# A change to a kernel

A Trainium2 kernel in raw Bass. Each change is traced through the code before it is run; then its result is given, and at the end why.

## The inputs

From the reference program:

~~~python
kernel_name = 'mk_adj_preln_d2_adj_r2_ae43e3'
~~~

The reference program's inputs, by name, type and shape:

~~~text
x: float32 [32, 256, 256]
adj: float32 [256, 256]
L0_gnn_weight: float32 [256, 256]
L0_gnn_bias: float32 [256]
L1_gnn_Wq: float32 [256, 256]
L1_gnn_bq: float32 [256]
L1_gnn_Wk: float32 [256, 256]
L1_gnn_bk: float32 [256]
L1_gnn_Wv: float32 [256, 256]
L1_gnn_bv: float32 [256]
L1_gnn_Wo: float32 [256, 256]
L1_gnn_bo: float32 [256]
~~~

## The kernel

This version passes the check below. Parts that the changes do not touch are left out, as marked.

~~~python
import math
from contextlib import ExitStack
import concourse.bass as bass
from concourse import mybir
class Batch:
    def __init__(self, u):
        self.u = u
    def plus(self, d):
        return Batch(self.u + d)
    def slot(self, ring):
        return self.u % ring
    def index(self):
        return self.u
    def count(self, per, k):
        return self.u * per + k
    def turn(self, ring, per, k):
        return self.u // ring * per + k
def wait(eng, sem, value):
    if isinstance(value, int) and value <= 0:
        return
    eng.wait_ge(sem, value)
def gnn_attention_kernel(nc, x, adj, w0, b0, wq, bq, wk, bk, wv, bv, wo, bo, out):
    f32, f32r = mybir.dt.float32, mybir.dt.float32r
    ALU = mybir.AluOpType
    ACT = mybir.ActivationFunctionType
    B, N, D = x.shape
    P = 128
    C = N // P
    K = D // P
    H = 8
    HD = D // H
    G = 2
    HG = H // G
    J = HG
    S_BANKS = 3
    LAST = B - 1
    SCALE = -1.0 / math.sqrt(HD)
    FAR = 1.0e9
    EPS = 1e-5
    BIG = 3.0e38
    HI, LO = 0, 1
    with ExitStack() as ctx:
        def sb(name, shape, dt=f32):
            return ctx.enter_context(nc.sbuf_tensor(name, shape, dt))
        def sem(name):
            return ctx.enter_context(nc.semaphore(name))
# ... lines 47 to 50 left out
        adj_nat = sb("adj_nat", [P, C, N])
        adj_f = sb("adj_f", [P, C, N])
        far = sb("far", [P, C, N])
        w_in = sb("w_in", [P, 5, K, D])
        wp = sb("wp", [P, 2, K, G, J * HD])
        adj_t = sb("adj_t", [P, 2, C, N], f32r)
        w0_s = sb("w0_s", [P, 2, K, D], f32r)
        wq_s = sb("wq_s", [P, 2, K, D], f32r)
        wk_s = sb("wk_s", [P, 2, K, D], f32r)
        wv_s = sb("wv_s", [P, 2, K, D], f32r)
        wo_s = sb("wo_s", [P, 2, K, D], f32r)
        b0_bc = sb("b0_bc", [P, D])
        c_bc = sb("c_bc", [P, D])
        bo_bc = sb("bo_bc", [P, D])
        bv_col = sb("bv_col", [P, K])
        bq_col = sb("bq_col", [P, G])
        bqs = sb("bqs", [P, G])
        bk_col = sb("bk_col", [P, G])
        xt = sb("xt", [P, 4, C, D])
        xb = sb("xb", [P, 2, C, D])
        st = [sb(f"st{n}", [P, C, 6]) for n in range(2)]
        mv = [sb(f"mv{n}", [P, C, 2]) for n in range(2)]
        ve = [sb(f"ve{n}", [P, 2, C]) for n in range(2)]
        rs = [sb(f"rs{n}", [P, C]) for n in range(2)]
        nb = [sb(f"nb{n}", [P, C]) for n in range(2)]
        h0 = sb("h0", [P, C, D])
        h0_s = sb("h0_s", [P, 2, C, D], f32r)
        yt = sb("yt", [P, K, N])
        yt_s = sb("yt_s", [P, 2, K, N], f32r)
        x1 = sb("x1", [P, C, D])
        x1c = sb("x1c", [P, 4, C, D])
        h1 = sb("h1", [P, C, D])
        h1t = sb("h1t", [P, K, N])
        h1t_s = sb("h1t_s", [P, 2, K, N], f32r)
        qk_f = sb("qk_f", [P, 2, G * N])
        qk_s = sb("qk_s", [P, 2, 2, 2, G * N], f32r)
        qk_st = sb("qk_st", [P, 2, 2, J, G * N], f32r)
        v_sb = sb("v_sb", [P, 4, C, D])
        probs = sb("probs", [P, 4, C, N])
        nmax = sb("nmax", [P, 2, H, C])
        zsum = sb("zsum", [P, 2, H, C])
        zinv = sb("zinv", [P, P])
        probs_t = sb("probs_t", [P, 2, H, C, N])
        zt = sb("zt", [P, G, N])
        attn = sb("attn", [P, G, N])
        attn_s = sb("attn_s", [P, 2, G, N], f32r)
        x2 = sb("x2", [P, 2, C, D])
        s_ps = [ctx.enter_context(nc.psum_tensor(f"s_ps{n}", [P, C, N], f32)) for n in range(S_BANKS)]
        pt_ps = [ctx.enter_context(nc.psum_tensor(f"pt_ps{n}", [P, C, N], f32)) for n in range(2)]
        o_ps = ctx.enter_context(nc.psum_tensor("o_ps", [P, G, N], f32))
        d_ps = [ctx.enter_context(nc.psum_tensor(f"d_ps{n}", [P, 2, N], f32)) for n in range(2)]
        wait_carrier = sem("wait_carrier")
        adj_in, w0_in, b0_in, qk_w_in, vo_w_in, bv_in, bias_in = map(
            sem, ("adj_in", "w0_in", "b0_in", "qk_w_in", "vo_w_in", "bv_in", "bias_in"))
        ident_zero, ident_ready = sem("ident_zero"), sem("ident_ready")
        adjt_mm, adjt_full, adjt_hi, adjt_ready = map(sem, ("adjt_mm", "adjt_full", "adjt_hi", "adjt_ready"))
        bqs_ready, w0_hi, w0_ready = map(sem, ("bqs_ready", "w0_hi", "w0_ready"))
        far_step, far_ready = sem("far_step"), sem("far_ready")
        wp_ready, w_hi, w_ready, c_mm, c_ready = map(sem, ("wp_ready", "w_hi", "w_ready", "c_mm", "c_ready"))
        x_in = [sem(f"x_in{n}") for n in range(4)]
        st_done = [sem("st0_done"), sem("st1_done")]
        mv_done = [sem("mv0_done"), sem("mv1_done")]
        ve_done = [sem("ve0_done"), sem("ve1_done")]
        rs_done = [sem("rs0_done"), sem("rs1_done")]
        nb_done = [sem("nb0_done"), sem("nb1_done")]
        xb_ready, h0_f, h0_hi, h0_lo = map(sem, ("xb_ready", "h0_f", "h0_hi", "h0_lo"))
        yt_mm, yt_f, yt_hi, yt_lo = map(sem, ("yt_mm", "yt_f", "yt_hi", "yt_lo"))
        out0_mm, x1_ready = sem("out0_mm"), sem("x1_ready")
        h1_ready, x1c_ready = sem("h1_ready"), sem("x1c_ready")
        h1t_mm, h1t_f, h1t_hi, h1t_lo = map(sem, ("h1t_mm", "h1t_f", "h1t_hi", "h1t_lo"))
        qk_proj = [sem("q_proj"), sem("k_proj")]
        qk_full = [sem("q_full"), sem("k_full")]
        qk_hi = [sem("q_hi"), sem("k_hi")]
        qk_lo = [sem("q_lo"), sem("k_lo")]
        v_mm, v_ready = sem("v_mm"), sem("v_ready")
        stacked = [[sem(f"stacked{p}_{j}") for j in range(J)] for p in range(2)]
        qk_mm, min_ready, exp_ready, pt_mm = map(sem, ("qk_mm", "min_ready", "exp_ready", "pt_mm"))
        pt_out = [sem("pt_out0"), sem("pt_out1")]
        pv_mm, zinv_ready, zt_mm, zt_ready = map(
            sem, ("pv_mm", "zinv_ready", "zt_mm", "zt_ready"))
        attn_f, attn_hi, attn_lo = sem("attn_f"), sem("attn_hi"), sem("attn_lo")
        out1_mm, x2_ready = sem("out1_mm"), sem("x2_ready")
        stored = [sem("stored0"), sem("stored1")]
        rows = lambda ap: ap.rearrange("(p c) d -> p c d", c=C)
        feat = lambda ap: ap.rearrange("(k p) n -> p k n", p=P)
        BIAS_LOADS = 1 + 2 * J
        def steps(step):
            for n in range(0, B - 2):
                step(Batch(n), n)
        def has(n, d):
            return n is None or 0 <= n + d <= LAST
        def ahead(b, h):
            return (b, h, 0) if h < H else (b.plus(1), h - H, 1)
        block = ctx.enter_context(nc.Block())
        @block.sync
        def _(sp):
            def load(dst, src, arrived, short=False):
                sp.dma_start(dst, src, allow_slow_non_contiguous=short).then_inc(arrived, 16)
            def load_x(b):
                sp.dma_start(xt[:, b.slot(4), :, :], rows(x[b.index(), :, :])).then_inc(x_in[b.slot(4)], 16)
            load_x(Batch(0))
            load(w_in[:, 0, :, :], feat(w0), w0_in)
            load(b0_bc[:, :], b0.partition_broadcast(P), b0_in)
# ... lines 154 to 161 left out
            for j in range(J):
                for col, src in ((bq_col, bq), (bk_col, bk)):
                    load(col[HD * j:HD * (j + 1), :],
                         src[2 * HD * j:2 * HD * (j + 1)].rearrange("(g d) -> d g", g=G), bias_in, short=True)
            def store(b):
                wait(sp, x2_ready, b.count(1, 1))
                sp.dma_start(rows(out[b.index(), :, :]), x2[:, b.slot(2), :, :]).then_inc(stored[b.slot(2)], 16)
            def stack(b):
                p = b.slot(2)
                wait(sp, qk_lo[1], b.count(1, 1))
                for j in range(J):
                    for r in range(4):
                        src = qk_s[HD * j:HD * (j + 1), p, :, :, :].rearrange("p t s n -> p (t s) n")
                        q_part, k_part = r % 2, 2 + r // 2
                        sp.dma_start(
                            qk_st[HD * r:HD * (r + 1), p, :, j, :].bitcast(f32),
                            src[:, q_part:k_part + 1:k_part - q_part, :].bitcast(f32),
                        ).then_inc(stacked[p][j], 16)
            def fill():
                load_x(Batch(3))
                sp.wait_ge(h0_lo, 1)
                sp.wait_ge(xb_ready, 1)
                load_x(Batch(4))
                for u in range(2):
                    stack(Batch(u))
            def step(b, n):
                if has(n, -2):
                    store(b.plus(-2))
                if has(n, 5):
                    nxt = b.plus(5)
                    wait(sp, h0_lo, nxt.count(1, -3))
                    if n is not None and n <= 2:
                        wait(sp, xb_ready, nxt.count(1, -3))
                    load_x(nxt)
                if has(n, 2):
                    stack(b.plus(2))
            def store_chunk(b, c):
                wait(sp, x2_ready, b.count(1, 1 + c))
                sp.dma_start(rows(out[b.index(), :, :])[:, c, :], x2[:, b.slot(2), c, :]).then_inc(
                    stored[b.slot(2)], 16)
            def drain():
                for u in range(B - 4, LAST):
                    store(Batch(u))
                for c in range(C):
                    store_chunk(Batch(LAST), c)
# ... lines 207 to 212 left out
        def _(pool):
# ... lines 214 to 222 left out
            def rest(dst, full, hi, done):
                nc.gpsimd.tensor_tensor(dst, full, hi.bitcast(f32), ALU.subtract).then_inc(done, 1)
            def factors(b, m, used):
                wait(pool, mv_done[m], b.count(1, 1))
                nc.gpsimd.tensor_tensor(ve[m][:, 1, :], mv[m][:, :, 0], minus_one[:, :], ALU.mult)
                nc.gpsimd.tensor_tensor(ve[m][:, 0, :], mv[m][:, :, 1], eps[:, :], ALU.add).then_inc(
                    ve_done[m], 1)
                wait(pool, used, b.count(1, 0))
                wait(pool, ve_done[m], b.count(1, 1))
                nc.gpsimd.tensor_tensor(rs[m][:, :], ve[m][:, 0, :], neghalf[:, :], ALU.pow).then_inc(
                    rs_done[m], 1)
                wait(pool, rs_done[m], b.count(1, 1))
                nc.gpsimd.tensor_tensor(nb[m][:, :], ve[m][:, 1, :], rs[m][:, :], ALU.mult).then_inc(
                    nb_done[m], 1)
            def add_b0(b):
                wait(pool, x_in[b.slot(4)], b.turn(4, 16, 16))
                wait(pool, x1_ready, b.count(1, -1))
                bc = b0_bc[:, :].unsqueeze(1).broadcast_to([P, C, D])
                nc.gpsimd.tensor_tensor(xb[:, b.slot(2), :, :], xt[:, b.slot(4), :, :], bc,
                                        ALU.add).then_inc(xb_ready, 1)
            def add_c(b):
                wait(pool, x1_ready, b.count(1, 1))
                wait(pool, x2_ready, b.count(1, -3))
                bc = c_bc[:, :].unsqueeze(1).broadcast_to([P, C, D])
                nc.gpsimd.tensor_tensor(x1c[:, b.slot(4), :, :], x1[:, :, :], bc,
                                        ALU.add).then_inc(x1c_ready, 1)
            def low_part(b, parts, full, hi_ready, used, done):
                wait(pool, hi_ready, b.count(1, 1))
                wait(pool, used, b.count(1, 0))
                rest(parts[:, LO], full[:, :, :], parts[:, HI], done)
            def qk_low_part(b, t):
                wait(pool, qk_hi[t], b.count(1, 1))
                r = b.slot(2)
                rest(qk_s[:, r, t, LO, :], qk_f[:, t, :], qk_s[:, r, t, HI, :], qk_lo[t])
            def weight_low_part(m):
                pool.wait_ge(w_hi, m + 1)
                parts, full = ((wq_s, wp[:, 0].rearrange("p k g n -> p k (g n)")),
                               (wk_s, wp[:, 1].rearrange("p k g n -> p k (g n)")),
                               (wv_s, w_in[:, 3]), (wo_s, w_in[:, 4]))[m]
                rest(parts[:, LO], full, parts[:, HI], w_ready)
            def fill():
                first = [Batch(u) for u in range(4)]
                factors(first[0], 0, h0_f)
                pool.wait_ge(b0_in, 16)
                add_b0(first[0])
                factors(first[1], 0, h0_f)
                add_b0(first[1])
                factors(first[2], 0, h0_f)
                weight_low_part(0)
                weight_low_part(1)
                factors(first[0], 1, h1_ready)
                pool.wait_ge(c_ready, 1)
                add_c(first[0])
                weight_low_part(2)
                add_b0(first[2])
                weight_low_part(3)
                factors(first[1], 1, h1_ready)
                add_c(first[1])
                factors(first[3], 0, h0_f)
                factors(first[2], 1, h1_ready)
                add_b0(first[3])
            def step(b, n):
# ... lines 285 to 292 left out
                if has(n, -1):
                    low_part(b.plus(-1), attn_s, attn, attn_hi, out1_mm, attn_lo)
                if has(n, 2):
                    qk_low_part(b.plus(2), 0)
# ... lines 297 to 302 left out
            def drain():
                for u in (LAST - 2, LAST - 1):
                    low_part(Batch(u), attn_s, attn, attn_hi, out1_mm, attn_lo)
            fill()
            steps(step)
            drain()
        @block.vector
        def _(dve):
            def split_constant(parts, full, hi_done, done):
                nc.vector.tensor_copy(parts[:, HI], full).then_inc(hi_done, 1)
                dve.wait_ge(hi_done, 1)
                nc.vector.tensor_tensor(parts[:, LO], full, parts[:, HI].bitcast(f32),
                                        ALU.subtract).then_inc(done, 1)
            def setup_adj():
                dve.wait_ge(adjt_mm, 1)
                nc.vector.tensor_copy(adj_f[:, :, :], pt_ps[0][:, :, :]).then_inc(adjt_full, 1)
                dve.wait_ge(adjt_full, 1)
                split_constant(adj_t, adj_f[:, :, :], adjt_hi, adjt_ready)
            def setup_w0():
                dve.wait_ge(w0_in, 16)
                split_constant(w0_s, w_in[:, 0], w0_hi, w0_ready)
            def setup_biases():
                dve.wait_ge(bias_in, 16 * BIAS_LOADS)
                nc.vector.tensor_scalar(bqs[:, :], bq_col[:, :], SCALE, None, ALU.mult).then_inc(bqs_ready, 1)
                dve.wait_ge(c_mm, 1)
                nc.vector.tensor_tensor(c_bc[:, :], pt_ps[1][:, 0, :], bo_bc[:, :], ALU.add).then_inc(c_ready, 1)
            def setup_far():
                by_chunk = adj_nat[:, :, :].rearrange("p c (k d) -> p c d k", d=C)
                for c in range(C):
                    nc.vector.tensor_scalar(far[:, c, :].rearrange("p (d k) -> p d k", d=C),
                                            by_chunk[:, c, :, :], -1.0, 1.0, ALU.mult,
                                            ALU.add).then_inc(far_step, 1)
                dve.wait_ge(far_step, C)
                nc.vector.tensor_scalar(far[:, :, :], far[:, :, :], FAR, None, ALU.mult).then_inc(far_ready, 1)
                dve.wait_ge(far_ready, 1)
            def high_part(b, parts, full, f_ready, used, done):
                wait(dve, f_ready, b.count(1, 1))
                wait(dve, used, b.count(1, 0))
                nc.vector.tensor_copy(parts[:, HI], full[:, :, :]).then_inc(done, 1)
            def split(b, parts, full, f_ready, used, hi_ready, lo_ready):
                high_part(b, parts, full, f_ready, used, hi_ready)
                wait(dve, hi_ready, b.count(1, 1))
                nc.vector.tensor_tensor(parts[:, LO], full[:, :, :], parts[:, HI].bitcast(f32),
                                        ALU.subtract).then_inc(lo_ready, 1)
            def qk_high_part(b, t):
                r = b.slot(2)
                wait(dve, qk_full[t], b.count(1, 1))
                for j in range(J):
                    wait(dve, stacked[r][j], b.turn(2, 64, 0))
                nc.vector.tensor_copy(qk_s[:, r, t, HI, :], qk_f[:, t, :]).then_inc(qk_hi[t], 1)
            def qk_split(b, t):
                qk_high_part(b, t)
                r = b.slot(2)
                wait(dve, qk_hi[t], b.count(1, 1))
                nc.vector.tensor_tensor(qk_s[:, r, t, LO, :], qk_f[:, t, :], qk_s[:, r, t, HI, :].bitcast(f32),
                                        ALU.subtract).then_inc(qk_lo[t], 1)
            def stats(b, src, m):
                for c in range(C):
                    last = nc.vector.bn_stats(st[m][:, c, :], src[:, c, :])
                last.then_inc(st_done[m], 1)
                wait(dve, st_done[m], b.count(1, 1))
                wait(dve, nb_done[m], b.count(1, 0))
                dve.sem_inc(wait_carrier)
                for c in range(C):
                    last = nc.vector.bn_aggr(mv[m][:, c, :], st[m][:, c, :])
                last.then_inc(mv_done[m], 1)
            def stats_x(b):
                wait(dve, x_in[b.slot(4)], b.turn(4, 16, 16))
                stats(b, xt[:, b.slot(4), :, :], 0)
            def graph_residual(b):
                wait(dve, out0_mm, b.count(1, 1))
                wait(dve, xb_ready, b.count(1, 1))
                wait(dve, x1c_ready, b.count(1, 0))
                wait(dve, h1_ready, b.count(1, 0))
                nc.vector.tensor_tensor(x1[:, :, :], d_ps[0][:, :, :], xb[:, b.slot(2), :, :],
                                        ALU.add).then_inc(x1_ready, 1)
            def stats_x1(b):
                wait(dve, x1_ready, b.count(1, 1))
                dve.sem_inc(wait_carrier)
                stats(b, x1, 1)
            def attention_residual(b):
                wait(dve, out1_mm, b.count(1, 1))
                wait(dve, x1c_ready, b.count(1, 1))
                wait(dve, stored[b.slot(2)], b.turn(2, 16, 0))
                nc.vector.tensor_tensor(x2[:, b.slot(2), :, :], d_ps[1][:, :, :],
                                        x1c[:, b.slot(4), :, :], ALU.add).then_inc(x2_ready, 1)
            def find_min(b, n, h):
                b, h, d = ahead(b, h)
                if has(n, d):
                    wait(dve, qk_mm, b.count(H, h + 1))
                    dve.sem_inc(wait_carrier)
                    bank = s_ps[h % S_BANKS]
                    for c in range(C):
                        last = nc.vector.tensor_tensor_reduce(
                            bank[:, c, :], bank[:, c, :], far[:, c, :], 1.0, BIG, ALU.add, ALU.min,
                            nmax[:, b.slot(2), h, c:c + 1])
                    last.then_inc(min_ready, 1)
            def move_probs(b, h):
                wait(dve, pt_mm, b.count(H, h + 1))
                wait(dve, pv_mm, b.count(1, -1))
                nc.vector.tensor_copy(probs_t[:, b.slot(2), h, :, :], pt_ps[h % 2][:, :, :]).then_inc(pt_out[h % 2], 1)
            def invert_sums(b):
                wait(dve, exp_ready, b.count(H, H))
                wait(dve, zt_mm, b.count(1, 0))
                nc.vector.reciprocal(
                    zinv[:, :].rearrange("p (j e) -> p j e", j=J)[:, :, 0:G * C].rearrange(
                        "p j (g c) -> p j g c", g=G),
                    zsum[:, b.slot(2), :, :].rearrange("p (g j) c -> p j g c", g=G)).then_inc(zinv_ready, 1)
            def spread_sums(b):
                wait(dve, zt_mm, b.count(1, 1))
                wait(dve, attn_f, b.count(1, 0))
                for g in range(G):
                    for c in range(C):
                        last = nc.vector.stream_shuffle(zt[:, g, P * c:P * (c + 1)], d_ps[0][:, 0, 0:P],
                                                        mask=[C * g + c] * HD)
                last.then_inc(zt_ready, 1)
            def invert_half(b, g):
                wait(dve, exp_ready, b.count(H, HG * (g + 1)))
                wait(dve, zt_mm, b.count(1, g))
                nc.vector.reciprocal(
                    zinv[:, :].rearrange("p (j e) -> p j e", j=J)[:, :, C * g:C * (g + 1)],
                    zsum[:, b.slot(2), HG * g:HG * (g + 1), :]).then_inc(zinv_ready, 1)
            def spread_half(b, g):
                wait(dve, zt_mm, b.count(1, 1 + g))
                wait(dve, attn_f, b.count(1, g))
                for c in range(C):
                    last = nc.vector.stream_shuffle(zt[:, g, P * c:P * (c + 1)], d_ps[0][:, 0, 0:P],
                                                    mask=[C * g + c] * HD)
                last.then_inc(zt_ready, 1)
            def normalise_half(b, g):
                wait(dve, zt_ready, b.count(1, 1 + g))
                wait(dve, pv_mm, b.count(1, 1 + g))
                wait(dve, attn_lo, b.count(1, g))
                nc.vector.tensor_tensor(attn[:, g, :], o_ps[:, g, :], zt[:, g, :], ALU.mult).then_inc(attn_f, 1)
            def split_half(b, g):
                wait(dve, attn_f, b.count(1, 1 + g))
                wait(dve, out1_mm, b.count(1, 0))
                nc.vector.tensor_copy(attn_s[:, HI, g, :], attn[:, g, :]).then_inc(attn_hi, 1)
                wait(dve, attn_hi, b.count(1, 1 + g))
                nc.vector.tensor_tensor(attn_s[:, LO, g, :], attn[:, g, :], attn_s[:, HI, g, :].bitcast(f32),
                                        ALU.subtract).then_inc(attn_lo, 1)
            def residual_chunk(b, c):
                wait(dve, out1_mm, b.count(1, 1 + c))
                wait(dve, x1c_ready, b.count(1, 1))
                wait(dve, stored[b.slot(2)], b.turn(2, 16, 0))
                nc.vector.tensor_tensor(x2[:, b.slot(2), c, :], s_ps[c][:, 0, :],
                                        x1c[:, b.slot(4), c, :], ALU.add).then_inc(x2_ready, 1)
            def normalise(b):
                wait(dve, zt_ready, b.count(1, 1))
                wait(dve, pv_mm, b.count(1, 1))
                wait(dve, attn_lo, b.count(1, 0))
                nc.vector.tensor_tensor(attn[:, :, :], o_ps[:, :, :], zt[:, :, :], ALU.mult).then_inc(attn_f, 1)
            def fill():
                first = [Batch(u) for u in range(4)]
                stats_x(first[0])
                setup_adj()
                split(first[0], h0_s, h0, h0_f, yt_mm, h0_hi, h0_lo)
                stats_x(first[1])
                setup_w0()
                stats_x(first[2])
                split(first[0], yt_s, yt, yt_f, out0_mm, yt_hi, yt_lo)
                split(first[1], h0_s, h0, h0_f, yt_mm, h0_hi, h0_lo)
                setup_biases()
                graph_residual(first[0])
                stats_x1(first[0])
                split(first[1], yt_s, yt, yt_f, out0_mm, yt_hi, yt_lo)
                split(first[2], h0_s, h0, h0_f, yt_mm, h0_hi, h0_lo)
                graph_residual(first[1])
                split(first[0], h1t_s, h1t, h1t_f, v_mm, h1t_hi, h1t_lo)
                stats_x1(first[1])
                split(first[2], yt_s, yt, yt_f, out0_mm, yt_hi, yt_lo)
                qk_split(first[0], 0)
                qk_split(first[0], 1)
                stats_x(first[3])
                graph_residual(first[2])
                split(first[1], h1t_s, h1t, h1t_f, v_mm, h1t_hi, h1t_lo)
                stats_x1(first[2])
                split(first[3], h0_s, h0, h0_f, yt_mm, h0_hi, h0_lo)
                setup_far()
                find_min(first[0], 0, 0)
                qk_split(first[1], 0)
                find_min(first[0], 0, 1)
                qk_split(first[1], 1)
            def step(b, n):
                for h in range(H):
                    if h == 4:
                        move_probs(b, 3)
                    find_min(b, n, h + 2)
                    if h == 0 and has(n, 4):
                        stats_x(b.plus(4))
                    if h == 1 and has(n, 3):
                        high_part(b.plus(3), yt_s, yt, yt_f, out0_mm, yt_hi)
                    if h == 1 and has(n, 2):
# ... lines 496 to 498 left out
                    if h == 5 and has(n, -1):
                        normalise(b.plus(-1))
                        high_part(b.plus(-1), attn_s, attn, attn_f, out1_mm, attn_hi)
                    if h == 5 and has(n, 2):
                        qk_high_part(b.plus(2), 0)
# ... lines 504 to 507 left out
                        move_probs(b, 6)
                    if h == 6 and has(n, 4):
                        high_part(b.plus(4), h0_s, h0, h0_f, yt_mm, h0_hi)
                    if h == 7:
                        move_probs(b, 7)
                    if h == 7 and has(n, 2):
                        qk_high_part(b.plus(2), 1)
                    if h == 7:
                        invert_sums(b)
                    if h == 7 and has(n, -1) and n < B - 3:
                        attention_residual(b.plus(-1))
            def drain():
                o, b, z = Batch(LAST - 2), Batch(LAST - 1), Batch(LAST)
                find_min(b, LAST - 1, 2)
                attention_residual(o.plus(-1))
                find_min(b, LAST - 1, 3)
                move_probs(b, 1)
                find_min(b, LAST - 1, 4)
                find_min(b, LAST - 1, 5)
                spread_sums(o)
                move_probs(b, 3)
                find_min(b, LAST - 1, 6)
                normalise(o)
                find_min(b, LAST - 1, 7)
                high_part(o, attn_s, attn, attn_f, out1_mm, attn_hi)
                find_min(z, LAST, 0)
                move_probs(b, 6)
                find_min(z, LAST, 1)
                move_probs(b, 7)
                invert_sums(b)
                find_min(z, LAST, 2)
                attention_residual(o)
                find_min(z, LAST, 3)
                move_probs(z, 1)
                find_min(z, LAST, 4)
                find_min(z, LAST, 5)
                spread_sums(b)
                move_probs(z, 3)
                find_min(z, LAST, 6)
                normalise(b)
                high_part(b, attn_s, attn, attn_f, out1_mm, attn_hi)
                find_min(z, LAST, 7)
                invert_half(z, 0)
                spread_half(z, 0)
                move_probs(z, 6)
                normalise_half(z, 0)
                split_half(z, 0)
                attention_residual(b)
                invert_half(z, 1)
                move_probs(z, 7)
                spread_half(z, 1)
                normalise_half(z, 1)
                split_half(z, 1)
                for c in range(C):
                    residual_chunk(z, c)
            fill()
            steps(step)
            drain()
        @block.scalar
        def _(act):
            nc.scalar.dma_start(adj_nat[:, :, :], rows(adj)).then_inc(adj_in, 16)
            def prepare_qk_weights():
                act.wait_ge(qk_w_in, 32)
                for k in range(K):
                    for m, s in ((0, SCALE), (1, 1.0)):
                        last = nc.scalar.activation(
                            wp[:, m, k, :, :].rearrange("p g (j d) -> p g j d", j=J),
                            w_in[:, 1 + m, k, :].rearrange("p (j g d) -> p g j d", j=J, g=G), ACT.Copy, scale=s)
                last.then_inc(wp_ready, 1)
                act.wait_ge(wp_ready, 1)
                for m, parts in enumerate((wq_s, wk_s)):
                    nc.scalar.activation(parts[:, HI], wp[:, m].rearrange("p k g n -> p k (g n)"),
                                         ACT.Copy).then_inc(w_hi, 1)
            def prepare_vo_weights():
                act.wait_ge(vo_w_in, 32)
                for m, parts in enumerate((wv_s, wo_s)):
                    nc.scalar.activation(parts[:, HI], w_in[:, 3 + m], ACT.Copy).then_inc(w_hi, 1)
            def normed(b, dst, src, m, used, ready):
                wait(act, nb_done[m], b.count(1, 1))
                wait(act, used, b.count(1, 0))
                for c in range(C):
                    last = nc.scalar.activation(dst[:, c, :], src[:, c, :], ACT.Relu, bias=nb[m][:, c:c + 1],
                                                scale=rs[m][:, c:c + 1])
                last.then_inc(ready, 1)
            def norm_x(b):
                normed(b, h0, xt[:, b.slot(4), :, :], 0, h0_lo, h0_f)
            def norm_x1(b):
                normed(b, h1, x1, 1, h1t_mm, h1_ready)
            def move(b, dst, bank, filled, used, ready, ring=1):
                wait(act, filled, b.count(1, 1))
                wait(act, used, b.count(1, 1 - ring))
                nc.scalar.activation(dst, bank[:, :, :], ACT.Copy).then_inc(ready, 1)
            def move_yt(b, bank=0):
                move(b, yt[:, :, :], d_ps[bank], yt_mm, yt_lo, yt_f)
            def move_h1t(b, bank=1):
                move(b, h1t[:, :, :], d_ps[bank], h1t_mm, h1t_lo, h1t_f)
            def move_v(b, bank=0):
                move(b, v_sb[:, b.slot(4), :, :], d_ps[bank], v_mm, x2_ready, v_ready, ring=4)
            def qk_move(b, t, col, bank=1):
                wait(act, qk_proj[t], b.count(1, 1))
                wait(act, qk_lo[t], b.count(1, 0))
                for g in range(G):
                    last = nc.scalar.activation(qk_f[:, t, N * g:N * (g + 1)], d_ps[bank][:, g, :], ACT.Identity,
                                                bias=col[:, g:g + 1])
                last.then_inc(qk_full[t], 1)
            def exponentials(b, n, h):
                b, h, d = ahead(b, h)
                if has(n, d):
                    wait(act, min_ready, b.count(H, h + 1))
                    wait(act, pt_mm, b.count(H, h + 1 - 4))
                    if h == 0:
# ... lines 619 to 625 left out
            def move_probs(b, h):
                wait(act, pt_mm, b.count(H, h + 1))
                wait(act, pv_mm, b.count(1, -1))
                nc.scalar.activation(probs_t[:, b.slot(2), h, :, :], pt_ps[h % 2][:, :, :], ACT.Copy).then_inc(
                    pt_out[h % 2], 1)
            def fill():
                first = [Batch(u) for u in range(4)]
                norm_x(first[0])
                prepare_qk_weights()
                move_yt(first[0], 1)
                norm_x(first[1])
                prepare_vo_weights()
                move_yt(first[1], 1)
                norm_x(first[2])
                norm_x1(first[0])
                move_h1t(first[0], 1)
                move_yt(first[2], 0)
                act.wait_ge(bqs_ready, 1)
                qk_move(first[0], 0, bqs, 1)
                qk_move(first[0], 1, bk_col, 0)
                norm_x1(first[1])
                move_v(first[0], 1)
                move_h1t(first[1], 1)
                norm_x(first[3])
                qk_move(first[1], 0, bqs, 0)
                norm_x1(first[2])
                qk_move(first[1], 1, bk_col, 1)
                exponentials(first[0], 0, 0)
                move_v(first[1], 0)
# ... lines 655 to 709 left out
            drain()
        @block.tensor
        def _(pe):
            def transpose_adj():
                pe.wait_ge(ident_ready, 1)
                pe.wait_ge(adj_in, 16)
                for d in range(C):
                    for c in range(C):
                        last = nc.tensor.transpose(pt_ps[0][:, d, P * c:P * (c + 1)], adj_nat[:, c, d::C],
                                                   ident[:, :])
                last.then_inc(adjt_mm, 1)
            def bias_product():
                pe.wait_ge(vo_w_in, 32)
                pe.wait_ge(bv_in, 16)
                for k in range(K):
                    last = nc.tensor.matmul(pt_ps[1][:, 0, :], bv_col[:, k:k + 1].broadcast_to([P, P]),
                                            w_in[:, 4, k, :], start=(k == 0), stop=(k == K - 1))
                last.then_inc(c_mm, 1)
            def product(dst, left, right, chunks):
                passes = [(k, a, b) for a, b in ((LO, HI), (HI, LO), (HI, HI)) for k in range(chunks)]
                for m, (k, a, b) in enumerate(passes):
                    last = nc.tensor.matmul(dst, left(a, k), right(b, k), start=(m == 0),
                                            stop=(m == len(passes) - 1))
                return last
            def aggregate(b, bank=0):
                wait(pe, h0_hi, b.count(1, 1))
                wait(pe, h0_lo, b.count(1, 1))
                for k in range(K):
                    last = product(d_ps[bank][:, k, :], lambda s, c: h0_s[:, s, c, P * k:P * (k + 1)],
                                   lambda s, c: adj_t[:, s, c, :], C)
                last.then_inc(yt_mm, 1)
            def graph_product(b, bank=0):
                wait(pe, yt_hi, b.count(1, 1))
                wait(pe, yt_lo, b.count(1, 1))
                for c in range(C):
                    last = product(d_ps[bank][:, c, :], lambda s, k: yt_s[:, s, k, P * c:P * (c + 1)],
                                   lambda s, k: w0_s[:, s, k, :], K)
                last.then_inc(out0_mm, 1)
            def transpose_h1(b, bank=1):
                wait(pe, h1_ready, b.count(1, 1))
                for k in range(K):
                    for c in range(C):
                        last = nc.tensor.transpose(d_ps[bank][:, k, P * c:P * (c + 1)],
                                                   h1[:, c, P * k:P * (k + 1)], ident[:, :])
                last.then_inc(h1t_mm, 1)
            def project_qk(b, t, w, bank=1):
                wait(pe, h1t_hi, b.count(1, 1))
                wait(pe, h1t_lo, b.count(1, 1))
                for g in range(G):
                    last = product(d_ps[bank][:, g, :], lambda s, k: w[:, s, k, P * g:P * (g + 1)],
                                   lambda s, k: h1t_s[:, s, k, :], K)
                last.then_inc(qk_proj[t], 1)
            def project_v(b, bank=0):
                for c in range(C):
                    last = product(d_ps[bank][:, c, :], lambda s, k: h1t_s[:, s, k, P * c:P * (c + 1)],
                                   lambda s, k: wv_s[:, s, k, :], K)
                last.then_inc(v_mm, 1)
            def scores(b, n, h):
                b, h, d = ahead(b, h)
                if has(n, d):
                    if h % 2 == 0:
                        wait(pe, stacked[b.slot(2)][h // 2], b.turn(2, 64, 64))
                    wait(pe, exp_ready, b.count(H, h - 2 if h >= S_BANKS else (-1, 0, -2)[h]))
                    for c in range(C):
                        last = nc.tensor.matmul(
                            s_ps[h % S_BANKS][:, c, :],
                            qk_st[:, b.slot(2), 0, h // 2, N * (h % 2) + P * c:N * (h % 2) + P * (c + 1)],
                            qk_st[:, b.slot(2), 1, h // 2, N * (h % 2):N * (h % 2 + 1)],
                            start=True, stop=True)
                    last.then_inc(qk_mm, 1)
            def transpose_probs(b, h):
                wait(pe, exp_ready, b.count(H, h + 1))
                wait(pe, pt_out[h % 2], b.count(HG, h // 2))
                for d in range(C):
                    for c in range(C):
                        last = nc.tensor.transpose(pt_ps[h % 2][:, d, P * c:P * (c + 1)],
                                                   probs[:, h % 4, c, P * d:P * (d + 1)], ident[:, :])
                last.then_inc(pt_mm, 1)
            def transpose_sums(b):
                wait(pe, zinv_ready, b.count(1, 1))
                nc.tensor.transpose(d_ps[0][:, 0, 0:P], zinv[:, :], ident[:, :]).then_inc(zt_mm, 1)
            def weighted(b):
                wait(pe, v_ready, b.count(1, 1))
                for half in range(2):
                    wait(pe, pt_out[half], b.count(HG, HG))
                wait(pe, attn_f, b.count(1, 0))
                for g in range(G):
                    for c in range(C):
                        for j in range(HG):
                            h = HG * g + j
                            last = nc.tensor.matmul(o_ps[HD * j:HD * (j + 1), g, :],
                                                    v_sb[:, b.slot(4), c, HD * h:HD * (h + 1)],
                                                    probs_t[:, b.slot(2), h, c, :], start=(c == 0),
                                                    stop=(c == C - 1))
                last.then_inc(pv_mm, 1)
            def weighted_half(b, g):
                wait(pe, v_ready, b.count(1, 1))
                for half in range(2):
                    wait(pe, pt_out[half], b.count(HG, HG // 2 * (g + 1)))
                wait(pe, attn_f, b.count(1, 0))
                for c in range(C):
                    for j in range(HG):
                        h = HG * g + j
                        last = nc.tensor.matmul(o_ps[HD * j:HD * (j + 1), g, :],
                                                v_sb[:, b.slot(4), c, HD * h:HD * (h + 1)],
                                                probs_t[:, b.slot(2), h, c, :], start=(c == 0),
                                                stop=(c == C - 1))
                last.then_inc(pv_mm, 1)
            def transpose_half(b, g):
                wait(pe, zinv_ready, b.count(1, 1 + g))
                nc.tensor.transpose(d_ps[0][:, 0, 0:P], zinv[:, :], ident[:, :]).then_inc(zt_mm, 1)
            def output_part(b, g, c):
                wait(pe, attn_hi, b.count(1, 1 + g))
                wait(pe, attn_lo, b.count(1, 1 + g))
                for m, (l, r) in enumerate(((LO, HI), (HI, LO), (HI, HI))):
                    last = nc.tensor.matmul(s_ps[c][:, 0, :], attn_s[:, l, g, P * c:P * (c + 1)], wo_s[:, r, g, :],
                                            start=(g == 0 and m == 0), stop=(g == G - 1 and m == 2))
                if g == G - 1:
                    last.then_inc(out1_mm, 1)
            def output_product(b):
                wait(pe, attn_hi, b.count(1, 1))
                wait(pe, attn_lo, b.count(1, 1))
                for c in range(C):
                    last = product(d_ps[1][:, c, :], lambda s, g: attn_s[:, s, g, P * c:P * (c + 1)],
                                   lambda s, g: wo_s[:, s, g, :], G)
                last.then_inc(out1_mm, 1)
            def fill():
                first = [Batch(u) for u in range(3)]
                transpose_adj()
                pe.wait_ge(adjt_ready, 1)
                aggregate(first[0], 1)
                bias_product()
                pe.wait_ge(w0_ready, 1)
                graph_product(first[0], 0)
                pe.wait_ge(yt_f, 1)
                aggregate(first[1], 1)
                pe.wait_ge(x1_ready, 1)
                graph_product(first[1], 0)
                pe.wait_ge(yt_f, 2)
                transpose_h1(first[0], 1)
                pe.wait_ge(x1_ready, 2)
                aggregate(first[2], 0)
                pe.wait_ge(h1t_f, 1)
                pe.wait_ge(w_ready, 1)
                project_qk(first[0], 0, wq_s, 1)
                pe.wait_ge(yt_f, 3)
                pe.wait_ge(w_ready, 2)
                project_qk(first[0], 1, wk_s, 0)
                pe.wait_ge(qk_full[0], 1)
                pe.wait_ge(w_ready, 4)
                project_v(first[0], 1)
                pe.wait_ge(qk_full[1], 1)
                graph_product(first[2], 0)
                pe.wait_ge(v_ready, 1)
                transpose_h1(first[1], 1)
                pe.wait_ge(x1_ready, 3)
                project_qk(first[1], 0, wq_s, 0)
                scores(first[0], 0, 0)
                pe.wait_ge(h1t_f, 2)
                project_qk(first[1], 1, wk_s, 1)
                scores(first[0], 0, 1)
                pe.wait_ge(qk_full[0], 2)
                project_v(first[1], 0)
            def step(b, n):
                for h in range(H):
# ... lines 875 to 900 left out
                    if h == 4 and has(n, 3):
                        if has(n, -1):
                            wait(pe, zt_ready, b.count(1, 0))
                        else:
                            wait(pe, yt_f, b.count(1, 4))
# ... lines 906 to 911 left out
                        project_v(b.plus(2))
                    if h == 7 and has(n, -1):
                        wait(pe, qk_full[1], b.count(1, 3))
                        output_product(b.plus(-1))
            def drain():
                o, b, z = Batch(LAST - 2), Batch(LAST - 1), Batch(LAST)
                scores(b, LAST - 1, 2)
                transpose_probs(b, 0)
                scores(b, LAST - 1, 3)
                transpose_probs(b, 1)
                scores(b, LAST - 1, 4)
                transpose_probs(b, 2)
                scores(b, LAST - 1, 5)
                wait(pe, v_ready, z.count(1, 0))
                transpose_sums(o)
                weighted(o)
                transpose_probs(b, 3)
                scores(b, LAST - 1, 6)
                transpose_probs(b, 4)
                scores(b, LAST - 1, 7)
                transpose_probs(b, 5)
                scores(z, LAST, 0)
                transpose_probs(b, 6)
                scores(z, LAST, 1)
                wait(pe, zt_ready, o.count(1, 1))
                project_v(z)
                transpose_probs(b, 7)
                scores(z, LAST, 2)
                wait(pe, x2_ready, o.count(1, 0))
                output_product(o)
                transpose_probs(z, 0)
                scores(z, LAST, 3)
                transpose_probs(z, 1)
                scores(z, LAST, 4)
                transpose_probs(z, 2)
                scores(z, LAST, 5)
                wait(pe, v_ready, z.count(1, 1))
                transpose_sums(b)
                weighted(b)
                transpose_probs(z, 3)
                scores(z, LAST, 6)
                transpose_probs(z, 4)
                scores(z, LAST, 7)
                transpose_probs(z, 5)
                wait(pe, x2_ready, b.count(1, 0))
                output_product(b)
                weighted_half(z, 0)
                transpose_probs(z, 6)
                wait(pe, zt_ready, b.count(1, 1))
                transpose_half(z, 0)
                transpose_probs(z, 7)
                wait(pe, min_ready, z.count(H, H))
                for c in range(C):
                    output_part(z, 0, c)
                wait(pe, zt_ready, z.count(1, 1))
                transpose_half(z, 1)
                weighted_half(z, 1)
                for c in range(C):
                    output_part(z, 1, c)
            fill()
            steps(step)
            drain()
_INS = ['x', 'adj', 'L0_gnn_weight', 'L0_gnn_bias', 'L1_gnn_Wq', 'L1_gnn_bq', 'L1_gnn_Wk', 'L1_gnn_bk',
        'L1_gnn_Wv', 'L1_gnn_bv', 'L1_gnn_Wo', 'L1_gnn_bo']
def kernel(**inputs):
    import numpy as _np
    import concourse.bacc as _bacc
    from concourse import mybir as _mybir
    from concourse.bass_utils import run_bass_kernel_spmd as _run
    nc = _bacc.Bacc("TRN2", target_bir_lowering=False, num_devices=1)
    arrays, args = {}, []
    for name in _INS:
        a = _np.ascontiguousarray(inputs[name])
        arrays[f"in_{name}_dram"] = a
        args.append(nc.dram_tensor(f"in_{name}_dram", a.shape, _mybir.dt.from_np(a.dtype), kind="ExternalInput").ap())
    args.append(nc.dram_tensor("out_0_dram", inputs["x"].shape, _mybir.dt.float32, kind="ExternalOutput").ap())
    gnn_attention_kernel(nc, *args)
    r = _run(nc, [arrays], core_ids=[0])
    return r.results[0]["out_0_dram"]
~~~

## The check

Each version is built for the chip and then run in the instruction-level simulator with its race detector on. The run must end, and the outputs must be finite and agree with the reference within bounds. A version can fail by a data race, a semaphore race, a deadlock, NaN or inf, wrong values, a read of memory that it has not written, or a refusal by the build. The simulator fills memory that was never written with NaN and refuses most reads of bytes that still belong to an earlier tile. The race detector takes semaphore waits and drains, with what follows from them, as order. Queue order serves between TensorE's matmuls and transposes, except in the row-tile case below; on another engine it does not order a compute instruction's write after an earlier compute instruction's read, whatever the distance. It also counts as data races, when nothing orders them, two engines on one PSUM bank and 32-partition quadrant, reads included; two matmuls from different row tiles of one tiling mode into one bank and quadrant; and two Pool instructions in which different Q7 cores both read or both write the same 16 partitions, the cores being counted from each operand's start partition. A wait on an engine's compute instruction covers its earlier compute instructions. Most reads of SBUF or PSUM bytes last written under another tensor's name are refused, padding included.

## Change 1, to the kernel above

~~~diff
--- before.py
+++ after.py
@@ -99,6 +99,7 @@
         pt_ps = [ctx.enter_context(nc.psum_tensor(f"pt_ps{n}", [P, C, N], f32)) for n in range(2)]
         o_ps = ctx.enter_context(nc.psum_tensor("o_ps", [P, G, N], f32))
         d_ps = [ctx.enter_context(nc.psum_tensor(f"d_ps{n}", [P, 2, N], f32)) for n in range(2)]
+        tail_ps = [o_ps, pt_ps[0]]
         wait_carrier = sem("wait_carrier")
         adj_in, w0_in, b0_in, qk_w_in, vo_w_in, bv_in, bias_in = map(
             sem, ("adj_in", "w0_in", "b0_in", "qk_w_in", "vo_w_in", "bv_in", "bias_in"))
@@ -441,6 +442,19 @@
                 wait(dve, attn_hi, b.count(1, 1 + g))
                 nc.vector.tensor_tensor(attn_s[:, LO, g, :], attn[:, g, :], attn_s[:, HI, g, :].bitcast(f32),
                                         ALU.subtract).then_inc(attn_lo, 1)
+            def normalise_quarter(b, g, q):
+                wait(dve, zt_ready, b.count(1, 1 + g))
+                wait(dve, pv_mm, b.count(1, 1 + g + q))
+                nc.vector.tensor_tensor(attn[:, g, P * q:P * (q + 1)], tail_ps[q][:, g, P * q:P * (q + 1)],
+                                        zt[:, g, P * q:P * (q + 1)], ALU.mult).then_inc(attn_f, 1)
+            def split_quarter(b, g, q):
+                wait(dve, attn_f, b.count(1, 1 + g + q))
+                nc.vector.tensor_copy(attn_s[:, HI, g, P * q:P * (q + 1)],
+                                      attn[:, g, P * q:P * (q + 1)]).then_inc(attn_hi, 1)
+                wait(dve, attn_hi, b.count(1, 1 + g + q))
+                nc.vector.tensor_tensor(attn_s[:, LO, g, P * q:P * (q + 1)], attn[:, g, P * q:P * (q + 1)],
+                                        attn_s[:, HI, g, P * q:P * (q + 1)].bitcast(f32),
+                                        ALU.subtract).then_inc(attn_lo, 1)
             def residual_chunk(b, c):
                 wait(dve, out1_mm, b.count(1, 1 + c))
                 wait(dve, x1c_ready, b.count(1, 1))
@@ -556,8 +570,9 @@
                 invert_half(z, 1)
                 move_probs(z, 7)
                 spread_half(z, 1)
-                normalise_half(z, 1)
-                split_half(z, 1)
+                for c in range(C):
+                    normalise_quarter(z, 1, c)
+                    split_quarter(z, 1, c)
                 for c in range(C):
                     residual_chunk(z, c)
             fill()
@@ -815,12 +830,23 @@
                                                 probs_t[:, b.slot(2), h, c, :], start=(c == 0),
                                                 stop=(c == C - 1))
                 last.then_inc(pv_mm, 1)
+            def weighted_quarter(b, g, q):
+                for half in range(2):
+                    wait(pe, pt_out[half], b.count(HG, HG // 2 * (g + 1)))
+                for c in range(C):
+                    for j in range(HG):
+                        h = HG * g + j
+                        last = nc.tensor.matmul(tail_ps[q][HD * j:HD * (j + 1), g, P * q:P * (q + 1)],
+                                                v_sb[:, b.slot(4), c, HD * h:HD * (h + 1)],
+                                                probs_t[:, b.slot(2), h, c, P * q:P * (q + 1)], start=(c == 0),
+                                                stop=(c == C - 1))
+                last.then_inc(pv_mm, 1)
             def transpose_half(b, g):
                 wait(pe, zinv_ready, b.count(1, 1 + g))
                 nc.tensor.transpose(d_ps[0][:, 0, 0:P], zinv[:, :], ident[:, :]).then_inc(zt_mm, 1)
             def output_part(b, g, c):
-                wait(pe, attn_hi, b.count(1, 1 + g))
-                wait(pe, attn_lo, b.count(1, 1 + g))
+                wait(pe, attn_hi, b.count(1, 1 + g + g * c))
+                wait(pe, attn_lo, b.count(1, 1 + g + g * c))
                 for m, (l, r) in enumerate(((LO, HI), (HI, LO), (HI, HI))):
                     last = nc.tensor.matmul(s_ps[c][:, 0, :], attn_s[:, l, g, P * c:P * (c + 1)], wo_s[:, r, g, :],
                                             start=(g == 0 and m == 0), stop=(g == G - 1 and m == 2))
@@ -960,12 +986,12 @@
                 wait(pe, zt_ready, b.count(1, 1))
                 transpose_half(z, 0)
                 transpose_probs(z, 7)
-                wait(pe, min_ready, z.count(H, H))
                 for c in range(C):
                     output_part(z, 0, c)
                 wait(pe, zt_ready, z.count(1, 1))
                 transpose_half(z, 1)
-                weighted_half(z, 1)
+                for c in range(C):
+                    weighted_quarter(z, 1, c)
                 for c in range(C):
                     output_part(z, 1, c)
             fill()
~~~

### Trace

1. The hunks, in order.
 - `tail_ps = [o_ps, pt_ps[0]]`: a Python list over two existing PSUM tensors, with no allocation.
 - DVE gains `normalise_quarter` and `split_quarter`, touching attn, attn_s, zt, tail_ps, attn_f, attn_hi and attn_lo.
 - The DVE drain replaces `normalise_half(z, 1)` and `split_half(z, 1)` with a loop over c=0,1 of the quarter pair.
 - PE gains `weighted_quarter`, which writes `tail_ps[q][.., g, P*q:P*(q+1)]` and increments pv_mm.
 - `output_part` now waits for `1 + g + g * c` on attn_hi and attn_lo.
 - The PE drain loses `wait(pe, min_ready, z.count(H, H))`, and `weighted_half(z, 1)` becomes two quarters.

2. Sizes. The bias product puts D columns in an N-wide row, and the transposes index 128-wide blocks of d_ps over K and C. The layout is consistent with N = D = 256, so C = K = 2, HD = 32 and HG = 4. Each [P, 2, 256] fp32 PSUM tensor takes 2 KiB, one bank. The total is 3 + 2 + 1 + 2 = 8 banks, unchanged by the list.

3. Semaphore counts, with L = LAST. Before z, each batch adds one to attn_f, attn_hi, attn_lo and pv_mm, so each stands at L.
 - pv_mm: `weighted_half(z, 0)` gives L+1, quarter 0 gives L+2, quarter 1 gives L+3. `normalise_quarter` waits for 1+1+q, so L+2 and L+3.
 - attn_f: `normalise_half(z, 0)` gives L+1, the quarters L+2 and L+3. `split_quarter` waits for L+2 and L+3.
 - attn_hi and attn_lo: `split_half(z, 0)` gives L+1, the quarters L+2 and L+3. `output_part` waits for L+1 at g=0 with either c, and for L+2 and L+3 at g=1 with c=0 and 1.
 - Every target is met by exactly the matching increment. For z all the attn increments come from DVE and all the pv_mm ones from PE. attn_lo for earlier batches comes from Pool, and `normalise_half(z, 0)` waits for L before DVE takes over.

4. Removed wait: can `output_part(z, 0, c)` write s_ps[0] or s_ps[1] while heads 6 and 7 are in use? Head 6 sits in bank 0 and head 7 in bank 1. DVE rewrites both in `find_min`, and ACT reads them in the exponentials. Just before, `transpose_probs(z, 7)` waits exp_ready for `b.count(H, 8)`. The exponential of head 7 itself waits `min_ready, b.count(H, h + 1)`, which is z's full 8. In addition, `output_part` waits attn_hi L+1, which DVE issues after `find_min(z, LAST, 7)`, and that wait covers DVE's earlier instructions. Both ACT and DVE are therefore done with the two banks. The exponential body is partly left out, but the printed wait and the exp_ready count carry this. The removed line was redundant.

5. Quarter 0 into o_ps. Columns [g=1, 0:128] share a bank with half 0, which DVE reads in `normalise_half(z, 0)`. Could PE collide with that read? PE has passed `wait(pe, attn_hi, L+1)` in `output_part(z, 0, 0)`, and that copy comes after DVE's wait on attn_f L+1. The read has completed. The start flag clears has_written bits across the bank and quadrant, but half 0's sum was complete and already consumed.

6. Quarter 1 into pt_ps[0], columns [1, 128:256]. The last earlier contents are the transposes of head 6. `weighted_quarter` waits `pt_out[0]` for z.count(4, 4), meaning heads 0, 2, 4 and 6 of z have been moved. `transpose_probs(z, 7)` uses pt_ps[1]. No later even-head transpose exists, so nothing else writes or reads pt_ps[0]. The handle is the same tensor object, so no name changes on the bytes. DVE reads only the 128 columns written, on all 128 partitions: j = 0..3 covers 32j to 32j+31.

7. Do the two quarters overlap DVE badly? After pv_mm reaches L+2, DVE reads o_ps while PE writes pt_ps[0]. These are different banks. DVE reads pt_ps[0] only at L+3, after the last quarter matmul; the next PE writes go to s_ps. With both quarters in one bank this would be a `PSUM_COLLISION`, and the second tensor avoids it.

8. Accumulation inside a quarter. For c=0 the four j matmuls each start in their own quadrant; for c=1 they accumulate there. The Trainium skill's PSUM page says zero regions are bank × quadrant, so one j's start does not clear another's bits. All contract over 128 partitions, so the row tile is the same. Operands are fp32, as in `weighted_half`, with 128 moving columns instead of 256; each output fits one bank.

9. Waits absent from `weighted_quarter`: v_ready and attn_f. `weighted_half(z, 0)` on the same PE queue waited for v_ready L+1 and attn_f L. The probs_t data for heads 4 to 7 is covered by both pt_out waits at 4 per half.

10. Waits absent from the DVE quarters. `normalise_half(z, 1)` had an attn_lo wait for L+1. Is it needed? The LO subtraction of `split_half(z, 0)` reads attn[:, 0, :], while the quarters write attn[:, 1, ...]; the bytes are disjoint. Pool's last whole-attn read was covered by attn_lo L in `normalise_half(z, 0)`, and DVE's own high_part read of attn by the attn_hi L+1 wait in `split_half(z, 0)`. `normalise_quarter` for q=1 writes columns 128:256 while the q=0 split reads 0:128, also disjoint. The missing out1_mm wait before writing attn_s at g=1 was taken for count L in `split_half(z, 0)`, so the output product of batch L-1 has finished reading. `output_part(z, 0, c)` reads only g=0.

11. Read-after-write on DVE: the copy waits for attn_f, the subtraction waits for attn_hi, and zt is covered by zt_ready L+2. Each producer is waited for.

12. Values. Quarter q holds query columns 128q to 128q+127, and zt and attn use the same columns. `output_part` chunk c reads attn_s at P*c, exactly quarter c, after L+2+c. In s_ps[c], g=0 starts the sum and g=1 adds; no other start touches s_ps[0] or s_ps[1] in between, since the quarters use other banks. `residual_chunk` c waits for out1_mm L+1+c, unchanged, and while chunk 0 is read PE writes only s_ps[1].

13. Deadlock. DVE's `move_probs(z, 7)` needs `transpose_probs(z, 7)`, which precedes `output_part(z, 0, 0)`. That part needs `split_half(z, 0)`, issued earlier on DVE. `spread_half(z, 1)` needs `transpose_half(z, 1)`, which needs zt_ready L+1 and zinv_ready L+2, both produced earlier on DVE. The quarters on PE wait only for moves already issued. No cycle appears.

14. Weighing. No fault was found. The riskiest new access is PE writing pt_ps[0] in quarter 1; `wait(pe, pt_out[half], b.count(HG, HG // 2 * (g + 1)))` closes it. Next comes the dropped min_ready wait, closed by exp_ready in `transpose_probs(z, 7)` and by attn_hi. Parts of the ACT drain are left out, but no printed line needs them to differ. The forecast is a pass.

Verdict before the run: it passes the check (chance of passing: 93 in 100).

### Result

The version passed the check.

## Why change 1 passed

A near version failed with a data race:

~~~text
PsumBankConflict: PSUM bank conflict (core 0): DVE READ(o_ps) and the earlier PE WRITE(o_ps) both use PSUM bank 5, partitions 0-31, and nothing orders them: the earlier instruction is PE instruction #4518 and engine DVE is only synchronized with PE instructions through #4513.
Prior Instruction I-13816 :  PE Matmult out=[dt.float32@o_ps_set+384:[[512, 32], [1, 128]]] in=[dt.float32@probs_t_set+6528:[[8192, 128], [1, 128]], dt.float32@v_sb_set+1920:[[2048, 128], [1, 32]]] start_tensor_calc=False stop_tensor_calc=True tile_size=(128, 32) tile_position=(0, 0) 
[cut]
~~~

From that version to this one:

~~~diff
--- before.py
+++ after.py
@@ -100,4 +100,5 @@
         o_ps = ctx.enter_context(nc.psum_tensor("o_ps", [P, G, N], f32))
         d_ps = [ctx.enter_context(nc.psum_tensor(f"d_ps{n}", [P, 2, N], f32)) for n in range(2)]
+        tail_ps = [o_ps, pt_ps[0]]
         wait_carrier = sem("wait_carrier")
         adj_in, w0_in, b0_in, qk_w_in, vo_w_in, bv_in, bias_in = map(
@@ -445,5 +446,5 @@
                 wait(dve, zt_ready, b.count(1, 1 + g))
                 wait(dve, pv_mm, b.count(1, 1 + g + q))
-                nc.vector.tensor_tensor(attn[:, g, P * q:P * (q + 1)], o_ps[:, g, P * q:P * (q + 1)],
+                nc.vector.tensor_tensor(attn[:, g, P * q:P * (q + 1)], tail_ps[q][:, g, P * q:P * (q + 1)],
                                         zt[:, g, P * q:P * (q + 1)], ALU.mult).then_inc(attn_f, 1)
             def split_quarter(b, g, q):
@@ -836,5 +837,5 @@
                     for j in range(HG):
                         h = HG * g + j
-                        last = nc.tensor.matmul(o_ps[HD * j:HD * (j + 1), g, P * q:P * (q + 1)],
+                        last = nc.tensor.matmul(tail_ps[q][HD * j:HD * (j + 1), g, P * q:P * (q + 1)],
                                                 v_sb[:, b.slot(4), c, HD * h:HD * (h + 1)],
                                                 probs_t[:, b.slot(2), h, c, P * q:P * (q + 1)], start=(c == 0),
~~~

The change lets DVE consume the first 128 columns of group 1 while PE computes the other 128. Disjoint columns do not help: the checker's unit is a PSUM bank and 32-partition quadrant, and the Trainium skill's PSUM page gives the same rule.

`normalise_quarter` for q=0 waits only for L+2 on pv_mm (L = LAST). That increment sits on quarter 0's last matmul, so nothing orders quarter 1's matmuls against the read. In the near version both used `o_ps`. The message names a write at element 384, which is 256 + 128: g=1, q=1. Its v_sb offset 1920 = 3·512 + 256 + 128 gives slot 3, c=1, h=4, hence j=0. Counting from #4513 as quarter 0's last matmul, #4518 is quarter 1's fifth, the c=1, j=0 one, which agrees. The DVE read is printed without its columns; the q=0 one is likely.

`tail_ps = [o_ps, pt_ps[0]]` puts quarter 1 in another bank. That bank is free: the wait on `pt_out[half]` for 4 moves per half covers head 6, and `transpose_probs(z, 7)` uses `pt_ps[1]`. DVE reads it only after pv_mm reaches L+3.

On a chip. No chip run of this version is shown, and a pass in the simulator leaves that open.

The trace in hindsight. The forecast was right. Step 7 decided it: it placed the quarters in different banks and named the collision that one bank would give, which is the near version's failure. Step 6 supplied the other half, that head 6 has left `pt_ps[0]`. The recounted targets in step 3 hold: pv_mm, attn_f and attn_hi reach L+1, L+2 and L+3 in `z`. The pass settles, for the checker, the doubts over the dropped `min_ready` wait in step 4 and the dropped attn_lo wait in step 10. Steps 4 and 6 touch left-out ACT lines, namely the exponential body and the moves that ACT makes, but rest on printed waits and counts.

To carry over. When a PSUM result is split so that one engine reads the first part while TensorE writes the next, check that the parts lie in different banks (or quadrants), since separate columns of one bank still conflict, and that the borrowed bank's last reader is waited for.
